# A change to a kernel

A Trainium2 kernel in raw Bass. Each change is traced through the code before it is run; then its result is given, and at the end why.

## The inputs

From the reference program:

~~~python
kernel_name = 'mk_cond_resid_d2_seqx_r4_212a3d'
~~~

The reference program's inputs, by name, type and shape:

~~~text
x: float32 [64, 64, 512]
cond_2048: float32 [64, 512]
L0_cond_W_ih: float32 [512, 1536]
L0_cond_W_hh: float32 [512, 1536]
L0_cond_b_ih: float32 [1536]
L0_cond_b_hh: float32 [1536]
L1_cond_coupling: float32 [512, 512]
L1_cond_bias: float32 [512]
~~~

## The kernel

This version passes the check below.

~~~python
from contextlib import ExitStack
import concourse.bass as bass
from concourse import mybir
P = 128
F32 = mybir.dt.float32
F32R = mybir.dt.float32r
F16 = mybir.dt.float16
I32 = mybir.dt.int32
ALU = mybir.AluOpType
ACT = mybir.ActivationFunctionType
AX = mybir.AxisListType
RED_MAX = bass.bass_isa.ReduceOp.max
DT = 0.01
EPSILON = 0.08
ALPHA = 0.7
BETA = 0.8
CLAMP = 20.0
HALF = DT / 2
DRIFT = HALF * EPSILON
B_STEP = DRIFT * BETA
STAGE_DT = (HALF, HALF, DT, DT / 6)
OWN = (1.0 + HALF, HALF, DT, 1.0 / 3 + DT / 6)
B_MAX = BETA * CLAMP - ALPHA
B_MIN = -BETA * CLAMP - ALPHA
CHUNK = 4
SLOTS = 4
PIECES = 2
MAG_WHH, MAG_COND, MAG_CPL = 0, 1, 2
AHEAD = 10
TANH_SCALE = 2.0 ** 15
def gru_rk4_kernel(nc, x_in, cond_in, wih_in, whh_in, cpl_in, bih_in, bhh_in, bias_in, out):
    T, _, _ = x_in.shape
    K = 4
    B = 64
    KB = K * B
    M3 = 12
    assert T % CHUNK == 0 and T >= 4 * CHUNK
    assert M3 == 3 * CHUNK
    LAST_PIECE = T // CHUNK * M3
    FIRST_PIECES = M3 + 6
    ctx = ExitStack()
    with ctx:
        def sb(name, shape, dt=F32):
            return ctx.enter_context(nc.sbuf_tensor(name, shape, dt))
        def bank(name):
            return ctx.enter_context(nc.psum_tensor(name, [P, 512], F32))
        def sem(name):
            return ctx.enter_context(nc.semaphore(name))
        wih_hi = sb("wih_hi", [P, K, 1536], F32R)
        wih_lo = sb("wih_lo", [P, K, 1536], F32R)
        whh_hi = sb("whh_hi", [P, K, 1536], F16)
        whh_lo = sb("whh_lo", [P, K, 1536], F16)
        cpl_hi = sb("cpl_hi", [P, K, 512], F16)
        cpl_lo = sb("cpl_lo", [P, K, 512], F16)
        whh_raw = sb("whh_raw", [P, K * 1536])
        cpl_raw = sb("cpl_raw", [P, K * 512])
        gi = [sb(f"gi{i}", [P, M3, CHUNK, B]) for i in range(2)]
        ring = sb("ring", [P, SLOTS, KB])
        xs_raw = sb("xs_raw", [P, SLOTS, KB])
        xs_hi = [sb(f"xs_hi{i}", [P, CHUNK, K, B], F32R) for i in range(2)]
        xs_lo = [sb(f"xs_lo{i}", [P, CHUNK, K, B], F32R) for i in range(2)]
        bih = sb("bih", [P, M3])
        bhh = sb("bhh", [P, M3])
        gi_bias = sb("gi_bias", [P, M3])
        rk_bias = sb("rk_bias", [P, K])
        n_bias = sb("n_bias", [P, KB])
        whh_mags = sb("whh_mags", [P, K])
        mags = sb("mags", [P, 3])
        allmags = sb("allmags", [P, 3])
        pow2 = sb("pow2", [P, 3])
        scale = sb("scale", [P, 3])
        gh_scale = sb("gh_scale", [P, 1])
        half_unscale = sb("half_unscale", [P, 1])
        rk_unscale = sb("rk_unscale", [P, 4])
        rk_scale = sb("rk_scale", [P, 1])
        minus_y = sb("minus_y", [P, 3])
        q = sb("q", [P, 4, KB])
        q_raw = sb("q_raw", [P, KB])
        th_hi = sb("th_hi", [P, KB], F16)
        th_lo = sb("th_lo", [P, KB], F16)
        cube = sb("cube", [P, KB])
        base = sb("base", [P, KB])
        q_step = sb("q_step", [P, KB])
        q_sum = sb("q_sum", [P, KB])
        b_state = sb("b_state", [P, KB])
        b_kept = sb("b_kept", [P, KB])
        b_raw = sb("b_raw", [P, KB])
        b_sum = sb("b_sum", [P, 2, KB])
        drive = sb("drive", [P, KB])
        e1_raw = sb("e1_raw", [P, KB])
        e1 = sb("e1", [P, KB])
        h = sb("h", [P, KB])
        h_hi = sb("h_hi", [P, KB], F16)
        h_lo = sb("h_lo", [P, KB], F16)
        rz = sb("rz", [P, 2 * KB])
        n_in = sb("n_in", [P, KB])
        n_gate = sb("n_gate", [P, KB])
        h_minus_n = sb("h_minus_n", [P, KB])
        z_part = sb("z_part", [P, KB])
        ps_rk = [bank(f"ps_rk{i}") for i in range(2)]
        ps_rz = bank("ps_rz")
        ps_n = bank("ps_n")
        ps_gi = [bank(f"ps_gi{i}") for i in range(PIECES)]
        ps_act = bank("ps_act")
        ps_own = bank("ps_own")
        th, sq = ps_act[:, 0:KB], ps_act[:, KB:2 * KB]
        y_b, part = ps_own[:, 0:KB], ps_own[:, KB:2 * KB]
        start_banks = ps_gi + [ps_act] + ps_rk + [ps_n]
        wih_loaded = [sem(f"wih_loaded{k}") for k in range(K)]
        whh_loaded = [sem(f"whh_loaded{k}") for k in range(K)]
        cpl_loaded = sem("cpl_loaded")
        cond_loaded = sem("cond_loaded")
        bias_loaded = sem("bias_loaded")
        x_loaded = [sem(f"x_loaded{i}") for i in range(SLOTS)]
        xs_loaded = [sem(f"xs_loaded{i}") for i in range(SLOTS)]
        stored = [sem(f"stored{i}") for i in range(SLOTS)]
        wih_hi_ready = sem("wih_hi_ready")
        wih_lo_ready = sem("wih_lo_ready")
        mags_ready = sem("mags_ready")
        allmags_ready = sem("allmags_ready")
        consts_ready = sem("consts_ready")
        max_steps = sem("max_steps")
        whh_scaling = sem("whh_scaling")
        cpl_scaling = sem("cpl_scaling")
        whh_hi_ready = sem("whh_hi_ready")
        whh_lo_ready = sem("whh_lo_ready")
        cpl_hi_ready = sem("cpl_hi_ready")
        cpl_lo_ready = sem("cpl_lo_ready")
        gi_bias_ready = sem("gi_bias_ready")
        n_bias_ready = sem("n_bias_ready")
        xs_hi_ready = sem("xs_hi_ready")
        xs_lo_ready = sem("xs_lo_ready")
        gi_summed = sem("gi_summed")
        gi_ready = sem("gi_ready")
        rz_marked = sem("rz_marked")
        rz_seeded = sem("rz_seeded")
        n_seeded = sem("n_seeded")
        rz_summed = sem("rz_summed")
        n_summed = sem("n_summed")
        rz_ready = sem("rz_ready")
        n_rh_ready = sem("n_rh_ready")
        n_in_ready = sem("n_in_ready")
        n_gate_ready = sem("n_gate_ready")
        h_minus_n_ready = sem("h_minus_n_ready")
        z_part_ready = sem("z_part_ready")
        h_ready = sem("h_ready")
        h_hi_ready = sem("h_hi_ready")
        h_lo_ready = sem("h_lo_ready")
        x1_ready = sem("x1_ready")
        drive_ready = sem("drive_ready")
        e1_raw_ready = sem("e1_raw_ready")
        e1_ready = sem("e1_ready")
        e1_seeded = sem("e1_seeded")
        e_seeded = sem("e_seeded")
        rk_summed = sem("rk_summed")
        q_ready = sem("q_ready")
        q_raw_ready = sem("q_raw_ready")
        th_ready = sem("th_ready")
        th_hi_ready = sem("th_hi_ready")
        th_lo_ready = sem("th_lo_ready")
        sq_ready = sem("sq_ready")
        cube_ready = sem("cube_ready")
        base_ready = sem("base_ready")
        q_step_ready = sem("q_step_ready")
        q_sum_ready = sem("q_sum_ready")
        y_ready = sem("y_ready")
        b_mid_ready = sem("b_mid_ready")
        b_sum_ready = sem("b_sum_ready")
        b_kept_ready = sem("b_kept_ready")
        b_raw_ready = sem("b_raw_ready")
        b_ready = sem("b_ready")
        out_ready = sem("out_ready")
        def wait(eng, s, value):
            if value > 0:
                eng.wait_ge(s, value)
        def rounds(u):
            return 16 * (u // SLOTS + 1)
        def piece_bank(g):
            if g < M3:
                return start_banks[g % len(start_banks)], max(0, g - len(start_banks) + 1)
            if g < M3 + PIECES:
                return ps_gi[g % PIECES], g - len(start_banks) + 1
            return ps_gi[g % PIECES], g - PIECES + 1
        def splits_x(t):
            return t + AHEAD < T
        def projects(t):
            return 1 <= t and first_piece(t) < LAST_PIECE
        def first_piece(t):
            return FIRST_PIECES + 3 * (t - 1)
        block = ctx.enter_context(nc.Block())
        @block.sync
        def _(sp):
            for u in range(SLOTS):
                sp.dma_start(ring[:, u, :], x_in[u, :, :]).then_inc(x_loaded[u], 16)
            for k in range(K):
                raw = gi[k // 2][:, :, :, :].rearrange("p m j b -> p (m j b)")
                sp.dma_start(raw[:, k % 2 * 1536:(k % 2 + 1) * 1536], wih_in[:, k, :]).then_inc(wih_loaded[k], 16)
            sp.dma_start(bih[:, :], bih_in).then_inc(bias_loaded, 16)
            sp.dma_start(bhh[:, :], bhh_in).then_inc(bias_loaded, 16)
            sp.dma_start(rk_bias[:, :], bias_in).then_inc(bias_loaded, 16)
            sp.dma_start(q[:, 0, :], cond_in).then_inc(cond_loaded, 16)
            sp.dma_start(h[:, :], cond_in).then_inc(cond_loaded, 16)
            for k in range(K):
                sp.dma_start(whh_raw[:, k * 1536:(k + 1) * 1536], whh_in[:, k * 1536:(k + 1) * 1536]).then_inc(whh_loaded[k], 16)
            for u in range(SLOTS, 2 * SLOTS):
                sp.dma_start(xs_raw[:, u % SLOTS, :], x_in[u, :, :]).then_inc(xs_loaded[u % SLOTS], 16)
            sp.dma_start(cpl_raw[:, :], cpl_in).then_inc(cpl_loaded, 16)
            def refill_xs(u):
                sp.wait_ge(xs_lo_ready, u - SLOTS + 1)
                sp.dma_start(xs_raw[:, u % SLOTS, :], x_in[u, :, :]).then_inc(xs_loaded[u % SLOTS], 16)
            for u in range(2 * SLOTS, AHEAD + SLOTS):
                refill_xs(u)
            def step(t):
                if t + AHEAD + SLOTS < T:
                    refill_xs(t + AHEAD + SLOTS)
                if 1 <= t <= T - SLOTS:
                    slot = (t - 1) % SLOTS
                    sp.wait_ge(stored[slot], rounds(t - 1))
                    sp.dma_start(ring[:, slot, :], x_in[t - 1 + SLOTS, :, :]).then_inc(x_loaded[slot], 16)
                sp.wait_ge(out_ready, t + 1)
                sp.dma_start(out[t, :, :], ring[:, t % SLOTS, :]).then_inc(stored[t % SLOTS], 16)
            for t in range(T):
                step(t)
            for s in stored:
                sp.wait_ge(s, 16 * (T // SLOTS))
        @block.tensor
        def _(pe):
            def product(ps, cols, w_hi, w_lo, w_cols, v_hi, v_lo, done, first=0, end=None, before_lo=None):
                count = 3 * cols * K
                for n in range(first, count if end is None else end):
                    part, r = divmod(n, cols * K)
                    m, k = divmod(r, K)
                    if part == 2 and r == 0 and before_lo is not None:
                        before_lo()
                    w = w_lo if part == 0 else w_hi
                    v = v_lo if part == 2 else v_hi
                    mm = nc.tensor.matmul(ps[:, m * B:(m + 1) * B], w[:, k, w_cols + m * P:w_cols + (m + 1) * P],
                                          v[:, k * B:(k + 1) * B], start=False, stop=(n == count - 1),
                                          skip_group_check=True)
                    if n == count - 1:
                        mm.then_inc(done, 1)
            def coupling(t, s):
                if s == 0:
                    pe.wait_ge(e1_seeded, t + 1)
                else:
                    pe.wait_ge(e_seeded, 3 * t + s)
                pe.wait_ge(th_hi_ready, 4 * t + s + 1)
                product(ps_rk[s % 2], K, cpl_hi, cpl_lo, 0, th_hi, th_lo, rk_summed,
                        before_lo=lambda: pe.wait_ge(th_lo_ready, 4 * t + s + 1))
            def gates_rz(u, first=0, end=None):
                if first == 0:
                    pe.wait_ge(rz_seeded, u + 1)
                    pe.wait_ge(h_hi_ready, u + 1)
                product(ps_rz, 2 * K, whh_hi, whh_lo, 0, h_hi, h_lo, rz_summed, first, end,
                        before_lo=lambda: pe.wait_ge(h_lo_ready, u + 1))
            def gates_n(u):
                pe.wait_ge(n_seeded, u + 1)
                pe.wait_ge(h_lo_ready, u + 1)
                product(ps_n, K, whh_hi, whh_lo, 8 * P, h_hi, h_lo, n_summed)
            def project(first, lo, hi):
                for n in range(lo, hi):
                    i, r = divmod(n, 3 * K)
                    k, part = divmod(r, 3)
                    g = first + i
                    m = g % M3
                    par = g // M3 % 2
                    ps, stored_first = piece_bank(g)
                    if r == 0:
                        pe.wait_ge(gi_ready, stored_first)
                    if part == 2:
                        w, v = wih_lo, xs_hi[par]
                    else:
                        w, v = wih_hi, (xs_hi, xs_lo)[part][par]
                    last = nc.tensor.matmul(ps[:, 0:CHUNK * B].rearrange("p (j b) -> p j b", j=CHUNK),
                                            w[:, k, m * P:(m + 1) * P], v[:, :, k, :],
                                            start=(r == 0), stop=(r == 3 * K - 1))
                    if r == 3 * K - 1:
                        last.then_inc(gi_summed, 1)
            pe.wait_ge(xs_hi_ready, CHUNK)
            pe.wait_ge(wih_hi_ready, 1)
            nc.tensor.matmul(ps_rz[:, :], wih_hi[:, 0, 0:P], xs_hi[0][:, 0:2, :, :].rearrange("p j k b -> p (j k b)"),
                             start=True, stop=True).then_inc(rz_marked, 1)
            pe.wait_ge(xs_lo_ready, CHUNK)
            for k in range(K):
                for part in range(3):
                    if part == 0:
                        pe.wait_ge(wih_hi_ready, k + 1)
                    if part == 2:
                        pe.wait_ge(wih_lo_ready, k + 1)
                    w, v = (wih_lo if part == 2 else wih_hi), (xs_lo[0] if part == 1 else xs_hi[0])
                    for m, ps in enumerate(start_banks):
                        last = nc.tensor.matmul(ps[:, 0:CHUNK * B].rearrange("p (j b) -> p j b", j=CHUNK),
                                                w[:, k, m * P:(m + 1) * P], v[:, :, k, :],
                                                start=(k == 0 and part == 0), stop=(k == K - 1 and part == 2))
                        if k == K - 1 and part == 2:
                            last.then_inc(gi_summed, 1)
            project(len(start_banks), 0, (M3 - len(start_banks)) * 3 * K)
            pe.wait_ge(xs_hi_ready, 2 * CHUNK)
            pe.wait_ge(xs_lo_ready, 2 * CHUNK)
            project(M3, 0, 2 * 3 * K)
            pe.wait_ge(h_hi_ready, 1)
            pe.wait_ge(h_lo_ready, 1)
            pe.wait_ge(rz_seeded, 1)
            pe.wait_ge(n_seeded, 1)
            for part, w, v in ((0, whh_hi, h_hi), (1, whh_hi, h_lo), (2, whh_lo, h_hi)):
                for k in range(K):
                    if part == 0:
                        pe.wait_ge(whh_hi_ready, k + 1)
                    if part == 2:
                        pe.wait_ge(whh_lo_ready, k + 1)
                    for m in range(M3):
                        ps, col = (ps_rz, m) if m < 2 * K else (ps_n, m - 2 * K)
                        last = nc.tensor.matmul(ps[:, col * B:(col + 1) * B], w[:, k, m * P:(m + 1) * P],
                                                v[:, k * B:(k + 1) * B], start=False,
                                                stop=(part == 2 and k == K - 1), skip_group_check=True)
                        if part == 2 and k == K - 1 and m in (2 * K - 1, M3 - 1):
                            last.then_inc(rz_summed if m < 2 * K else n_summed, 1)
            project(M3 + 2, 0, 2 * 3 * K)
            gates_rz(1, 0, 64)
            pe.wait_ge(cpl_lo_ready, K)
            def step(t):
                more_gates = t + 2 < T
                more_pieces = projects(t)
                first = first_piece(t)
                coupling(t, 0)
                if t == 0:
                    gates_rz(1, 64)
                    gates_n(1)
                if more_pieces:
                    pe.wait_ge(xs_hi_ready, CHUNK * ((first + 2) // M3 + 1))
                    pe.wait_ge(xs_lo_ready, CHUNK * ((first + 2) // M3 + 1))
                    project(first, 0, 18)
                coupling(t, 1)
                if t == 0:
                    project(M3 + 4, 0, 2 * 3 * K)
                if more_pieces:
                    project(first, 18, 36)
                coupling(t, 2)
                if more_gates:
                    gates_rz(t + 2, 0, 72)
                coupling(t, 3)
                if more_gates:
                    gates_rz(t + 2, 72)
                    gates_n(t + 2)
            for t in range(T):
                step(t)
        @block.scalar
        def _(act):
            def split_x_hi(u):
                if u < SLOTS:
                    act.wait_ge(x_loaded[u], 16)
                    src = ring
                else:
                    act.wait_ge(xs_loaded[u % SLOTS], rounds(u - SLOTS))
                    src = xs_raw
                if u >= 2 * CHUNK:
                    act.wait_ge(gi_summed, M3 * (u // CHUNK - 1))
                nc.scalar.activation(xs_hi[u // CHUNK % 2][:, u % CHUNK, :, :].rearrange("p k b -> p (k b)"),
                                     src[:, u % SLOTS, :], ACT.Copy).then_inc(xs_hi_ready, 1)
            def store_gi(g):
                act.wait_ge(gi_summed, g + 1)
                m = g % M3
                nc.scalar.activation(gi[g // M3 % 2][:, m, :, :].rearrange("p j b -> p (j b)"),
                                     piece_bank(g)[0][:, 0:CHUNK * B], ACT.Identity,
                                     bias=gi_bias[:, m:m + 1], scale=1.0).then_inc(gi_ready, 1)
            def seed_rz(u):
                act.wait_ge(gi_ready, M3 * (u // CHUNK) + 2 * K)
                act.wait_ge(rz_ready, u) if not (u == 0) else act.wait_ge(rz_marked, 1)
                nc.scalar.activation(ps_rz[:, :].rearrange("p (m b) -> p m b", b=B),
                                     gi[u // CHUNK % 2][:, 0:2 * K, u % CHUNK, :], ACT.Copy,
                                     scale=gh_scale[:, 0:1]).then_inc(rz_seeded, 1)
            def seed_n(u):
                act.wait_ge(n_rh_ready, u) if u else act.wait_ge(gi_ready, M3)
                nc.scalar.activation(ps_n[:, 0:KB], n_bias[:, :], ACT.Copy).then_inc(n_seeded, 1)
            def gate_rz(u):
                act.wait_ge(rz_summed, u + 1)
                nc.scalar.activation(rz[:, :], ps_rz[:, :], ACT.Tanh, scale=half_unscale[:, 0:1]).then_inc(rz_ready, 1)
            def split_h_hi(u):
                act.wait_ge(h_ready, u + 1)
                nc.scalar.activation(h_hi[:, :], h[:, :], ACT.Copy, scale=scale[:, MAG_COND:MAG_COND + 1]).then_inc(h_hi_ready, 1)
            def gate_n(u):
                act.wait_ge(n_in_ready, u + 1)
                nc.scalar.activation(n_gate[:, :], n_in[:, :], ACT.Tanh).then_inc(n_gate_ready, 1)
            def seed_e1(u):
                act.wait_ge(e1_raw_ready, u + 1)
                nc.scalar.activation(ps_rk[0][:, 0:KB], e1_raw[:, :], ACT.Copy, scale=rk_scale[:, 0:1]).then_inc(e1_seeded, 1)
            def scale_e1(u):
                act.wait_ge(e1_raw_ready, u + 1)
                nc.scalar.activation(e1[:, :], e1_raw[:, :], ACT.Copy, scale=rk_scale[:, 0:1]).then_inc(e1_ready, 1)
            def keep_b(t):
                wait(act, b_ready, t)
                nc.scalar.activation(b_kept[:, :], b_state[:, :], ACT.Copy, scale=1.0 - B_STEP / 3).then_inc(b_kept_ready, 1)
            def tanh(t, s):
                wait(act, q_ready, 4 * t + s)
                nc.scalar.activation(th, q[:, s, :], ACT.Tanh).then_inc(th_ready, 1)
            def tanh_hi(t, s):
                act.wait_ge(th_ready, 4 * t + s + 1)
                nc.scalar.activation(th_hi[:, :], th, ACT.Copy, scale=TANH_SCALE).then_inc(th_hi_ready, 1)
            def square(t, s):
                nc.scalar.activation(sq, q[:, s, :], ACT.Square,
                                     scale=(STAGE_DT[s] / 3) ** 0.5).then_inc(sq_ready, 1)
            for u in range(CHUNK):
                split_x_hi(u)
            for k in range(K):
                act.wait_ge(wih_loaded[k], 16)
                raw = gi[k // 2][:, :, :, :].rearrange("p m j b -> p (m j b)")
                nc.scalar.activation(wih_hi[:, k, :], raw[:, k % 2 * 1536:(k % 2 + 1) * 1536],
                                     ACT.Copy).then_inc(wih_hi_ready, 1)
            act.wait_ge(gi_bias_ready, 2)
            act.wait_ge(wih_lo_ready, K)
            for g in range(8):
                store_gi(g)
            for u in range(CHUNK, 2 * CHUNK):
                split_x_hi(u)
            for g in range(8, M3 - 2):
                store_gi(g)
            def split_whh_hi(k):
                nc.scalar.activation(whh_hi[:, k, :], whh_raw[:, k * 1536:(k + 1) * 1536], ACT.Copy,
                                     scale=scale[:, MAG_WHH:MAG_WHH + 1]).then_inc(whh_hi_ready, 1)
            act.wait_ge(whh_scaling, 8)
            split_whh_hi(0)
            split_whh_hi(1)
            for g in range(M3 - 2, M3):
                store_gi(g)
            seed_rz(0)
            act.wait_ge(n_bias_ready, 1)
            seed_n(0)
            split_whh_hi(2)
            split_whh_hi(3)
            for g in range(M3, M3 + 2):
                store_gi(g)
            act.wait_ge(cpl_scaling, 4)
            for k in range(K):
                nc.scalar.activation(cpl_hi[:, k, :], cpl_raw[:, k * 512:(k + 1) * 512], ACT.Copy,
                                     scale=scale[:, MAG_CPL:MAG_CPL + 1]).then_inc(cpl_hi_ready, 1)
            tanh(0, 0)
            tanh_hi(0, 0)
            square(0, 0)
            act.wait_ge(consts_ready, 2)
            keep_b(0)
            gate_rz(0)
            seed_rz(1)
            store_gi(M3 + 2)
            gate_n(0)
            seed_n(1)
            split_h_hi(0)
            seed_e1(0)
            scale_e1(0)
            store_gi(M3 + 3)
            for u in range(2 * CHUNK, AHEAD):
                split_x_hi(u)
            def step(t):
                more_cells = t + 1 < T
                more_gates = t + 2 < T
                more_pieces = projects(t)
                first = first_piece(t)
                if t > 0:
                    tanh(t, 0)
                    tanh_hi(t, 0)
                    square(t, 0)
                if more_cells:
                    gate_rz(t + 1)
                if more_gates:
                    seed_rz(t + 2)
                tanh(t, 1)
                tanh_hi(t, 1)
                square(t, 1)
                if more_cells:
                    gate_n(t + 1)
                if more_pieces:
                    store_gi(first)
                if more_gates:
                    seed_n(t + 2)
                tanh(t, 2)
                tanh_hi(t, 2)
                square(t, 2)
                if more_cells:
                    split_h_hi(t + 1)
                if splits_x(t):
                    split_x_hi(t + AHEAD)
                if t == 0:
                    store_gi(M3 + 4)
                if more_pieces:
                    store_gi(first + 1)
                tanh(t, 3)
                tanh_hi(t, 3)
                square(t, 3)
                if t == 0:
                    store_gi(M3 + 5)
                if more_pieces:
                    store_gi(first + 2)
                if more_cells:
                    keep_b(t + 1)
                    seed_e1(t + 1)
                    scale_e1(t + 1)
            for t in range(T):
                step(t)
        @block.vector
        def _(dve):
            def fma(dst, a, c, b, done, op1=ALU.add):
                nc.vector.scalar_tensor_tensor(out=dst, in0=a, scalar=c, in1=b, op0=ALU.mult, op1=op1).then_inc(done, 1)
            def tt(dst, a, b, op, done):
                nc.vector.tensor_tensor(dst, a, b, op).then_inc(done, 1)
            def cell_n_rh(u):
                dve.wait_ge(n_summed, u + 1)
                dve.wait_ge(rz_ready, u + 1)
                nc.vector.scalar_tensor_tensor(out=part, in0=rz[:, 0:KB], scalar=1.0, in1=ps_n[:, 0:KB],
                                               op0=ALU.add, op1=ALU.mult).then_inc(n_rh_ready, 1)
            def cell_n_in(u):
                dve.wait_ge(n_rh_ready, u + 1)
                dve.wait_ge(gi_ready, M3 * (u // CHUNK + 1))
                fma(n_in[:, :].rearrange("p (m b) -> p m b", b=B), part.rearrange("p (m b) -> p m b", b=B),
                    half_unscale[:, 0:1], gi[u // CHUNK % 2][:, 8:12, u % CHUNK, :], n_in_ready)
            def cell_z(u):
                dve.wait_ge(h_minus_n_ready, u + 1)
                nc.vector.scalar_tensor_tensor(out=z_part[:, :], in0=rz[:, KB:2 * KB], scalar=1.0, in1=h_minus_n[:, :],
                                               op0=ALU.add, op1=ALU.mult).then_inc(z_part_ready, 1)
            def cell_h(u):
                dve.wait_ge(z_part_ready, u + 1)
                fma(h[:, :], z_part[:, :], 0.5, n_gate[:, :], h_ready)
            def split_h_lo(u):
                dve.wait_ge(h_hi_ready, u + 2)
                fma(h_lo[:, :], h[:, :], scale[:, MAG_COND:MAG_COND + 1], h_hi[:, :], h_lo_ready, ALU.subtract)
            for k in range(K):
                dve.wait_ge(wih_hi_ready, k + 1)
                raw = gi[k // 2][:, :, :, :].rearrange("p m j b -> p (m j b)")
                nc.vector.tensor_tensor(wih_lo[:, k, :], raw[:, k % 2 * 1536:(k % 2 + 1) * 1536],
                                        wih_hi[:, k, :].bitcast(F32), ALU.subtract).then_inc(wih_lo_ready, 1)
            dve.wait_ge(bias_loaded, 48)
            nc.vector.tensor_tensor(gi_bias[:, 0:8], bih[:, 0:8], bhh[:, 0:8], ALU.add).then_inc(gi_bias_ready, 1)
            nc.vector.tensor_copy(gi_bias[:, 8:12], bih[:, 8:12]).then_inc(gi_bias_ready, 1)
            nc.vector.tensor_scalar(rk_bias[:, :], rk_bias[:, :], -ALPHA / BETA, None, op0=ALU.add).then_inc(consts_ready, 1)
            dve.wait_ge(cond_loaded, 32)
            nc.vector.tensor_scalar(b_state[:, :], q[:, 0, :], BETA, -ALPHA, op0=ALU.mult, op1=ALU.add).then_inc(consts_ready, 1)
            def largest(dst, src, done):
                nc.vector.tensor_reduce(dst, src, AX.X, ALU.max, apply_absolute_value=True).then_inc(done, 1)
            def powers(lo, hi, done):
                nc.vector.tensor_scalar(pow2[:, lo:hi].bitcast(I32), mags[:, lo:hi].bitcast(I32), 0x7F800000, None,
                                        op0=ALU.bitwise_and).then_inc(done, 1)
                dve.wait_ge(done, 3 if hi - lo > 1 else 2)
                nc.vector.tensor_scalar(pow2[:, lo:hi], pow2[:, lo:hi], 2.0 ** -14, None, op0=ALU.mult).then_inc(done, 1)
                dve.wait_ge(done, 4 if hi - lo > 1 else 3)
                nc.vector.reciprocal(scale[:, lo:hi], pow2[:, lo:hi]).then_inc(done, 1)
            largest(mags[:, MAG_COND:MAG_COND + 1], q[:, 0, :], max_steps)
            for k in range(K):
                dve.wait_ge(whh_loaded[k], 16)
                largest(whh_mags[:, k:k + 1], whh_raw[:, k * 1536:(k + 1) * 1536], max_steps)
            dve.wait_ge(max_steps, 1 + K)
            largest(mags[:, MAG_WHH:MAG_WHH + 1], whh_mags[:, :], mags_ready)
            dve.wait_ge(allmags_ready, 1)
            nc.vector.tensor_scalar(mags[:, MAG_WHH:MAG_WHH + 1], allmags[:, MAG_WHH:MAG_WHH + 1], 2.0 ** -60, None,
                                    op0=ALU.max).then_inc(whh_scaling, 1)
            nc.vector.tensor_scalar(mags[:, MAG_COND:MAG_COND + 1], allmags[:, MAG_COND:MAG_COND + 1], 1.0, None,
                                    op0=ALU.max).then_inc(whh_scaling, 1)
            dve.wait_ge(whh_scaling, 2)
            powers(MAG_WHH, MAG_COND + 1, whh_scaling)
            dve.wait_ge(whh_scaling, 5)
            nc.vector.tensor_tensor(gh_scale[:, :], scale[:, MAG_WHH:MAG_WHH + 1], scale[:, MAG_COND:MAG_COND + 1],
                                    ALU.mult).then_inc(whh_scaling, 1)
            nc.vector.tensor_tensor(half_unscale[:, :], pow2[:, MAG_WHH:MAG_WHH + 1], pow2[:, MAG_COND:MAG_COND + 1],
                                    ALU.mult).then_inc(whh_scaling, 1)
            dve.wait_ge(whh_scaling, 7)
            nc.vector.tensor_scalar(half_unscale[:, :], half_unscale[:, :], 0.5, None, op0=ALU.mult).then_inc(whh_scaling, 1)
            nc.vector.tensor_scalar(h_hi[:, :], h[:, :], scale[:, MAG_COND:MAG_COND + 1], None, op0=ALU.mult).then_inc(h_hi_ready, 1)
            nc.vector.tensor_scalar(n_bias[:, :].rearrange("p (m b) -> p m b", b=B),
                                    bhh[:, 8:12].unsqueeze(2).broadcast_to([P, K, B]), gh_scale[:, 0:1], None,
                                    op0=ALU.mult).then_inc(n_bias_ready, 1)
            split_h_lo(-1)
            dve.wait_ge(cpl_loaded, 16)
            largest(mags[:, MAG_CPL:MAG_CPL + 1], cpl_raw[:, :], mags_ready)
            def split_whh_lo(k):
                dve.wait_ge(whh_hi_ready, k + 1)
                fma(whh_lo[:, k, :], whh_raw[:, k * 1536:(k + 1) * 1536], scale[:, MAG_WHH:MAG_WHH + 1], whh_hi[:, k, :],
                    whh_lo_ready, ALU.subtract)
            split_whh_lo(0)
            split_whh_lo(1)
            dve.wait_ge(allmags_ready, 2)
            nc.vector.tensor_scalar(mags[:, MAG_CPL:MAG_CPL + 1], allmags[:, MAG_CPL:MAG_CPL + 1], 2.0 ** -60, None,
                                    op0=ALU.max).then_inc(cpl_scaling, 1)
            dve.wait_ge(cpl_scaling, 1)
            powers(MAG_CPL, MAG_CPL + 1, cpl_scaling)
            split_whh_lo(2)
            split_whh_lo(3)
            dve.wait_ge(cpl_scaling, 4)
            nc.vector.tensor_scalar(rk_scale[:, :], scale[:, MAG_CPL:MAG_CPL + 1], TANH_SCALE, None,
                                    op0=ALU.mult).then_inc(cpl_scaling, 1)
            for s in range(4):
                nc.vector.tensor_scalar(rk_unscale[:, s:s + 1], pow2[:, MAG_CPL:MAG_CPL + 1], STAGE_DT[s] / TANH_SCALE, None,
                                        op0=ALU.mult).then_inc(cpl_scaling, 1)
            dve.wait_ge(cpl_scaling, 5)
            for s in range(3):
                nc.vector.tensor_scalar(minus_y[:, s:s + 1], rk_scale[:, :], -DRIFT * (1, 1, 2)[s], None,
                                        op0=ALU.mult).then_inc(cpl_scaling, 1)
            def split_cpl_lo(k):
                dve.wait_ge(cpl_hi_ready, k + 1)
                fma(cpl_lo[:, k, :], cpl_raw[:, k * 512:(k + 1) * 512], scale[:, MAG_CPL:MAG_CPL + 1], cpl_hi[:, k, :],
                    cpl_lo_ready, ALU.subtract)
            def split_tanh_lo(t, s):
                dve.wait_ge(th_hi_ready, 4 * t + s + 1)
                dve.wait_ge(sq_ready, 4 * t + s + 1)
                fma(th_lo[:, :], th, TANH_SCALE, th_hi[:, :], th_lo_ready, ALU.subtract)
            def stage_cube(t, s):
                dve.wait_ge(sq_ready, 4 * t + s + 1)
                if s == 1:
                    dve.wait_ge(n_in_ready, min(t + 2, T))
                nc.vector.scalar_tensor_tensor(out=cube[:, :] if s == 0 else part, in0=sq, scalar=-OWN[s], in1=q[:, s, :],
                                               op0=ALU.add, op1=ALU.mult).then_inc(cube_ready, 1)
            def stage_base(t, s):
                dve.wait_ge(cube_ready, 4 * t + s + 1)
                if s < 3:
                    tt(base[:, :], q[:, 0, :], part, ALU.subtract, base_ready)
                else:
                    dve.wait_ge(q_sum_ready, t + 1)
                    fma(base[:, :], q_sum[:, :], 1.0 / 3, part, base_ready, ALU.subtract)
            def stage_q(t, s):
                dve.wait_ge(rk_summed, 4 * t + s + 1)
                if s == 0:
                    dve.wait_ge(cube_ready, 4 * t + 1)
                    fma(q[:, 1, :], ps_rk[0][:, 0:KB], rk_unscale[:, 0:1], cube[:, :], q_ready, ALU.subtract)
                elif s < 3:
                    dve.wait_ge(base_ready, 3 * t + s)
                    fma(q[:, s + 1, :], ps_rk[s % 2][:, 0:KB], rk_unscale[:, s:s + 1], base[:, :], q_ready)
                else:
                    dve.wait_ge(base_ready, 3 * t + 3)
                    fma(q_raw[:, :], ps_rk[1][:, 0:KB], rk_unscale[:, 3:4], base[:, :], q_raw_ready)
            def clip_q(t):
                dve.wait_ge(q_raw_ready, t + 1)
                nc.vector.tensor_scalar(q[:, 0, :], q_raw[:, :], -CLAMP, CLAMP, op0=ALU.max, op1=ALU.min).then_inc(q_ready, 1)
            def stage_y(t, s):
                wait(dve, q_ready, 4 * t + s)
                if s == 0:
                    wait(dve, b_ready, t)
                    wait(dve, b_raw_ready, t)
                    tt(y_b, q[:, 0, :], b_state[:, :], ALU.subtract, y_ready)
                else:
                    dve.wait_ge(b_mid_ready, 2 * t + s)
                    tt(y_b, q[:, s, :], y_b, ALU.subtract, y_ready)
            def stage_b(t, s):
                dve.wait_ge(e_seeded, 3 * t + s + 1)
                dve.wait_ge(b_sum_ready, 3 * t + s + 1)
                fma(y_b, y_b, B_STEP, b_state[:, :], b_mid_ready)
            def seed_e(t, s):
                dve.wait_ge(y_ready, 3 * t + s)
                dve.wait_ge(e1_ready, t + 1)
                fma(ps_rk[s % 2][:, 0:KB], y_b, minus_y[:, s - 1:s], e1[:, :], e_seeded)
            def start_e(u):
                dve.wait_ge(drive_ready, u + 1)
                wait(dve, b_ready, u)
                fma(e1_raw[:, :], b_state[:, :], -1.0 / BETA, drive[:, :], e1_raw_ready)
            def sum_b(t, s):
                dve.wait_ge(y_ready, 3 * t + s + 1)
                if s == 0:
                    dve.wait_ge(b_kept_ready, t + 1)
                    fma(b_sum[:, 0, :], y_b, B_STEP / 3, b_kept[:, :], b_sum_ready)
                elif s == 1:
                    dve.wait_ge(b_sum_ready, 3 * t + 1)
                    fma(b_sum[:, 1, :], y_b, 2.0 * B_STEP / 3, b_sum[:, 0, :], b_sum_ready)
                else:
                    dve.wait_ge(b_sum_ready, 3 * t + 2)
                    dve.wait_ge(e_seeded, 3 * t + 3)
                    fma(y_b, y_b, (2.0 - 2.0 * B_STEP) * B_STEP / 3, b_sum[:, 1, :], b_sum_ready)
            def end_q_sum(t):
                dve.wait_ge(q_step_ready, t + 1)
                dve.wait_ge(q_ready, 4 * t + 2)
                fma(q_sum[:, :], q[:, 2, :], 2.0, q_step[:, :], q_sum_ready)
            def end_b(t):
                dve.wait_ge(b_sum_ready, 3 * t + 3)
                dve.wait_ge(q_ready, 4 * t + 3)
                fma(b_raw[:, :], q[:, 3, :], B_STEP / 3, y_b, b_raw_ready)
            def clip_b(t):
                dve.wait_ge(b_raw_ready, t + 1)
                nc.vector.tensor_scalar(b_state[:, :], b_raw[:, :], B_MIN, B_MAX, op0=ALU.max, op1=ALU.min).then_inc(b_ready, 1)
            split_cpl_lo(0)
            split_tanh_lo(0, 0)
            stage_cube(0, 0)
            cell_n_rh(0)
            split_cpl_lo(1)
            cell_n_in(0)
            split_cpl_lo(2)
            dve.wait_ge(n_gate_ready, 1)
            tt(h_minus_n[:, :], h[:, :], n_gate[:, :], ALU.subtract, h_minus_n_ready)
            split_cpl_lo(3)
            cell_z(0)
            stage_y(0, 0)
            cell_h(0)
            dve.wait_ge(x_loaded[0], 16)
            dve.wait_ge(xs_lo_ready, 1)
            dve.wait_ge(h_ready, 1)
            tt(ring[:, 0, :], ring[:, 0, :], h[:, :], ALU.add, x1_ready)
            dve.wait_ge(x1_ready, 1)
            tt(drive[:, :].rearrange("p (k b) -> p k b", b=B), ring[:, 0, :].rearrange("p (k b) -> p k b", b=B),
               rk_bias[:, :].unsqueeze(2).broadcast_to([P, K, B]), ALU.add, drive_ready)
            start_e(0)
            split_h_lo(0)
            def step(t):
                more_cells = t + 1 < T
                if t > 0:
                    stage_y(t, 0)
                seed_e(t, 1)
                sum_b(t, 0)
                if t > 0:
                    split_tanh_lo(t, 0)
                    stage_cube(t, 0)
                if more_cells:
                    cell_n_rh(t + 1)
                stage_b(t, 0)
                stage_q(t, 0)
                if more_cells:
                    cell_n_in(t + 1)
                stage_y(t, 1)
                seed_e(t, 2)
                split_tanh_lo(t, 1)
                stage_cube(t, 1)
                sum_b(t, 1)
                stage_base(t, 1)
                if more_cells:
                    cell_z(t + 1)
                stage_b(t, 1)
                stage_q(t, 1)
                if more_cells:
                    cell_h(t + 1)
                stage_y(t, 2)
                seed_e(t, 3)
                split_tanh_lo(t, 2)
                stage_cube(t, 2)
                sum_b(t, 2)
                stage_base(t, 2)
                if more_cells:
                    split_h_lo(t + 1)
                stage_q(t, 2)
                end_q_sum(t)
                end_b(t)
                split_tanh_lo(t, 3)
                stage_cube(t, 3)
                clip_b(t)
                stage_base(t, 3)
                if more_cells:
                    start_e(t + 1)
                stage_q(t, 3)
                clip_q(t)
            for t in range(T):
                step(t)
        @block.gpsimd
        def _(pool):
            def add(dst, a, b, done):
                nc.gpsimd.tensor_tensor(dst, a, b, ALU.add).then_inc(done, 1)
            def subtract(dst, a, b, done):
                nc.gpsimd.tensor_tensor(dst, a, b, ALU.subtract).then_inc(done, 1)
            def split_x_lo(u):
                pool.wait_ge(xs_hi_ready, u + 1)
                half = u // CHUNK % 2
                src = ring if u < SLOTS else xs_raw
                subtract(xs_lo[half][:, u % CHUNK, :, :].rearrange("p k b -> p (k b)"), src[:, u % SLOTS, :],
                         xs_hi[half][:, u % CHUNK, :, :].rearrange("p k b -> p (k b)").bitcast(F32), xs_lo_ready)
            def cell_d(u):
                pool.wait_ge(n_gate_ready, u + 1)
                wait(pool, h_ready, u)
                subtract(h_minus_n[:, :], h[:, :], n_gate[:, :], h_minus_n_ready)
            def cell_x1(u):
                pool.wait_ge(x_loaded[u % SLOTS], rounds(u))
                pool.wait_ge(h_ready, u + 1)
                add(ring[:, u % SLOTS, :], ring[:, u % SLOTS, :], h[:, :], x1_ready)
            def cell_drive(u):
                pool.wait_ge(x1_ready, u + 1)
                add(drive[:, :].rearrange("p (k b) -> p k b", b=B), ring[:, u % SLOTS, :].rearrange("p (k b) -> p k b", b=B),
                    rk_bias[:, :].unsqueeze(2).broadcast_to([P, K, B]), drive_ready)
            def add_out(t):
                pool.wait_ge(q_ready, 4 * t + 4)
                add(ring[:, t % SLOTS, :], ring[:, t % SLOTS, :], q[:, 0, :], out_ready)
            def step_q(t):
                pool.wait_ge(q_ready, 4 * t + 1)
                subtract(q_step[:, :], q[:, 1, :], q[:, 0, :], q_step_ready)
            for u in range(CHUNK):
                split_x_lo(u)
            pool.wait_ge(mags_ready, 1)
            nc.gpsimd.partition_all_reduce(allmags[:, 0:MAG_CPL], mags[:, 0:MAG_CPL], P, RED_MAX).then_inc(allmags_ready, 1)
            for u in range(CHUNK, 2 * CHUNK):
                split_x_lo(u)
            pool.wait_ge(mags_ready, 2)
            nc.gpsimd.partition_all_reduce(allmags[:, MAG_CPL:MAG_CPL + 1], mags[:, MAG_CPL:MAG_CPL + 1], P,
                                           RED_MAX).then_inc(allmags_ready, 1)
            for u in range(2 * CHUNK, AHEAD):
                split_x_lo(u)
            def step(t):
                more_cells = t + 1 < T
                if t >= 1:
                    pool.wait_ge(y_ready, 3 * t + 1)
                    add_out(t - 1)
                step_q(t)
                if more_cells:
                    cell_d(t + 1)
                    cell_x1(t + 1)
                if splits_x(t):
                    pool.wait_ge(h_lo_ready, t + 3)
                    split_x_lo(t + AHEAD)
                if more_cells:
                    cell_drive(t + 1)
            for t in range(T):
                step(t)
            add_out(T - 1)
def kernel(x, cond_2048, L0_cond_W_ih, L0_cond_W_hh, L0_cond_b_ih, L0_cond_b_hh, L1_cond_coupling, L1_cond_bias):
    import numpy as np
    import concourse.bacc as bacc
    from concourse.bass_utils import run_bass_kernel_spmd
    x, cond, wih, whh, bih, bhh, cpl, bias = (np.asarray(a) for a in (
        x, cond_2048, L0_cond_W_ih, L0_cond_W_hh, L0_cond_b_ih, L0_cond_b_hh, L1_cond_coupling, L1_cond_bias))
    NB, T, D = x.shape
    K = D // 128
    def rows(w):
        return np.ascontiguousarray(w.reshape(K, 128, -1).transpose(1, 0, 2))
    arrays = {
        "x": np.ascontiguousarray(x.reshape(NB, T, K, 128).transpose(1, 3, 2, 0)).reshape(T, 128, K * NB),
        "cond": rows(cond.T).reshape(128, K * NB),
        "wih": rows(wih),
        "whh": rows(whh).reshape(128, K * 3 * D),
        "cpl": rows(cpl.T).reshape(128, K * D),
        "bih": np.ascontiguousarray(bih.reshape(-1, 128).T),
        "bhh": np.ascontiguousarray(bhh.reshape(-1, 128).T),
        "bias": np.ascontiguousarray(bias.reshape(-1, 128).T),
    }
    nc = bacc.Bacc("TRN2", target_bir_lowering=False, num_devices=1)
    args = [nc.dram_tensor(n + "_in", a.shape, mybir.dt.from_np(a.dtype), kind="ExternalInput").ap() for n, a in arrays.items()]
    out = nc.dram_tensor("out", (T, 128, K * NB), F32, kind="ExternalOutput").ap()
    gru_rk4_kernel(nc, *args, out)
    r = run_bass_kernel_spmd(nc, [{n + "_in": a for n, a in arrays.items()}], core_ids=[0])
    got = r.results[0]["out"].reshape(T, 128, K, NB).transpose(3, 0, 2, 1).reshape(NB, T, D)
    return np.ascontiguousarray(got)
~~~

## The check

Each version is built for the chip and then run in the instruction-level simulator with its race detector on. The run must end, and the outputs must be finite and agree with the reference within bounds. A version can fail by a data race, a semaphore race, a deadlock, NaN or inf, wrong values, a read of memory that it has not written, or a refusal by the build. The simulator fills memory that was never written with NaN and refuses most reads of bytes that still belong to an earlier tile.

## Change 1, to the kernel above

~~~diff
--- before.py
+++ after.py
@@ -97,6 +97,8 @@
         n_gate = sb("n_gate", [P, KB])
         h_minus_n = sb("h_minus_n", [P, KB])
         z_part = sb("z_part", [P, KB])
+        z_gate = sb("z_gate", [P, KB])
+        half = sb("half", [P, 1])
         ps_rk = [bank(f"ps_rk{i}") for i in range(2)]
         ps_rz = bank("ps_rz")
         ps_n = bank("ps_n")
@@ -143,6 +145,8 @@
         n_gate_ready = sem("n_gate_ready")
         h_minus_n_ready = sem("h_minus_n_ready")
         z_part_ready = sem("z_part_ready")
+        z_gate_ready = sem("z_gate_ready")
+        half_ready = sem("half_ready")
         h_ready = sem("h_ready")
         h_hi_ready = sem("h_hi_ready")
         h_lo_ready = sem("h_lo_ready")
@@ -381,6 +385,11 @@
             def gate_n(u):
                 act.wait_ge(n_in_ready, u + 1)
                 nc.scalar.activation(n_gate[:, :], n_in[:, :], ACT.Tanh).then_inc(n_gate_ready, 1)
+            def gate_z(u):
+                act.wait_ge(rz_ready, u + 1)
+                wait(act, z_part_ready, u)
+                nc.scalar.activation(z_gate[:, :], rz[:, KB:2 * KB], ACT.Identity, bias=half[:, 0:1],
+                                     scale=0.5).then_inc(z_gate_ready, 1)
             def seed_e1(u):
                 act.wait_ge(e1_raw_ready, u + 1)
                 nc.scalar.activation(ps_rk[0][:, 0:KB], e1_raw[:, :], ACT.Copy, scale=rk_scale[:, 0:1]).then_inc(e1_seeded, 1)
@@ -437,6 +446,7 @@
             tanh_hi(0, 0)
             square(0, 0)
             act.wait_ge(consts_ready, 2)
+            act.wait_ge(half_ready, 1)
             keep_b(0)
             gate_rz(0)
             seed_rz(1)
@@ -467,6 +477,7 @@
                 square(t, 1)
                 if more_cells:
                     gate_n(t + 1)
+                    gate_z(t + 1)
                 if more_pieces:
                     store_gi(first)
                 if more_gates:
@@ -532,6 +543,7 @@
             nc.vector.tensor_scalar(rk_bias[:, :], rk_bias[:, :], -ALPHA / BETA, None, op0=ALU.add).then_inc(consts_ready, 1)
             dve.wait_ge(cond_loaded, 32)
             nc.vector.tensor_scalar(b_state[:, :], q[:, 0, :], BETA, -ALPHA, op0=ALU.mult, op1=ALU.add).then_inc(consts_ready, 1)
+            nc.vector.tensor_scalar(half[:, :], rk_bias[:, 0:1], 0.0, 0.5, op0=ALU.mult, op1=ALU.add).then_inc(half_ready, 1)
             def largest(dst, src, done):
                 nc.vector.tensor_reduce(dst, src, AX.X, ALU.max, apply_absolute_value=True).then_inc(done, 1)
             def powers(lo, hi, done):
@@ -713,12 +725,8 @@
                 stage_cube(t, 1)
                 sum_b(t, 1)
                 stage_base(t, 1)
-                if more_cells:
-                    cell_z(t + 1)
                 stage_b(t, 1)
                 stage_q(t, 1)
-                if more_cells:
-                    cell_h(t + 1)
                 stage_y(t, 2)
                 seed_e(t, 3)
                 split_tanh_lo(t, 2)
@@ -756,6 +764,14 @@
                 pool.wait_ge(n_gate_ready, u + 1)
                 wait(pool, h_ready, u)
                 subtract(h_minus_n[:, :], h[:, :], n_gate[:, :], h_minus_n_ready)
+            def cell_z(u):
+                pool.wait_ge(z_gate_ready, u)
+                pool.wait_ge(h_minus_n_ready, u + 1)
+                nc.gpsimd.tensor_tensor(z_part[:, :], z_gate[:, :], h_minus_n[:, :], ALU.mult).then_inc(z_part_ready, 1)
+            def cell_h(u):
+                pool.wait_ge(z_part_ready, u + 1)
+                pool.wait_ge(h_lo_ready, u + 1)
+                add(h[:, :], z_part[:, :], n_gate[:, :], h_ready)
             def cell_x1(u):
                 pool.wait_ge(x_loaded[u % SLOTS], rounds(u))
                 pool.wait_ge(h_ready, u + 1)
@@ -789,6 +805,8 @@
                 step_q(t)
                 if more_cells:
                     cell_d(t + 1)
+                    cell_z(t + 1)
+                    cell_h(t + 1)
                     cell_x1(t + 1)
                 if splits_x(t):
                     pool.wait_ge(h_lo_ready, t + 3)
~~~

### Trace

**Step 1. The hunks.**
- Allocations: SBUF `z_gate` [P, 256] and `half` [P, 1].
- Semaphores: `z_gate_ready` and `half_ready`.
- ACT `gate_z(u)`: reads `rz[:, KB:2*KB]` and `half`, writes `z_gate`; waits `rz_ready`, `z_part_ready`.
- ACT preamble: `act.wait_ge(half_ready, 1)`.
- ACT step: `gate_z(t + 1)` after `gate_n(t + 1)`.
- DVE preamble: one `tensor_scalar` reads `rk_bias[:, 0:1]` and writes `half`.
- DVE step: `cell_z(t+1)` and `cell_h(t+1)` are removed; `cell_z(0)` and `cell_h(0)` stay.
- Pool: new `cell_z`, `cell_h`, called between `cell_d` and `cell_x1`.

**Step 2. Space and operands.** Growth is 1024 + 4 bytes per partition, small. The Pool operands are all SBUF, elementwise fp32. `gate_z` uses `ACT.Identity` with a [P, 1] bias and an immediate scale, a form that the Trainium skill's ScalarE page gives. No refusal is visible.

**Step 3. Arithmetic.** The old pair gave `(rz+1)*(h-n)`, then `0.5*z_part + n`. The new one gives `z_gate = 0.5*rz + 0.5`, `z_part = z_gate*(h-n)`, `h = z_part + n`. These are equal up to rounding. Cell 0 keeps the DVE pair with its own 0.5 factor, so the two forms do not mix in one cell.

**Step 4. Counts.** `gate_z` runs for u = 1..T-1, so after `gate_z(u)` `z_gate_ready` is u; Pool waits `z_gate_ready, u`. At u=1 that is 1, at u=5 it is 5, at T-1 it is T-1. `z_part_ready` is 1 from DVE `cell_z(0)`, then u+1 from Pool. Can the two engines' increments mix? Pool `cell_z(1)` needs `z_gate_ready` 1, whose ACT producer waited `z_part_ready, 1`. They are ordered. `h_ready`: `cell_d(1)` waits `h_ready, 1`, from DVE, before Pool adds its own. Ordered too.

**Step 5. Can the waits form a cycle?** At t=0, ACT `gate_z(1)` needs `rz_ready` 2, from its own `gate_rz(1)`, and `z_part_ready` 1, from the DVE preamble. Pool `cell_h(1)` needs `h_lo_ready` 2, from `split_h_lo(0)` in the DVE preamble. ACT `split_h_hi(1)` needs `h_ready` 2 from Pool; DVE `split_h_lo(1)` needs `h_hi_ready` 3. At a middle t, `cell_h(t+1)` needs `h_lo_ready` t+2, from `split_h_lo(t)` in step t-1. On the last trip with a cell, t = T-2, the same holds. Every edge points backward in program order, so nothing waits in a ring.

**Step 6. Overwriting `h` from Pool.** Readers of the old `h` at u:
- `split_h_lo(u-1)` raises `h_lo_ready` to u+1, which `cell_h` waits for.
- `split_h_hi(u-1)` is covered because that split waited `h_hi_ready, u + 1`.
- `cell_d(u)` is covered by `h_minus_n_ready, u + 1`.
- `cell_x1(u-1)` is covered by `cell_drive(u-1)`'s `x1_ready, u`; for u=1 DVE waited `x1_ready, 1` before `split_h_lo(0)`.

**Step 7. Reuse of the other buffers.** `z_gate` is rewritten after `z_part_ready, u`, so after `cell_z(u-1)`. `h_minus_n` is rewritten by `cell_d(u)` after `h_ready, u`, which follows `z_part_ready, u`. `z_part` is rewritten after that same `h_ready`. `rz` is rewritten by `gate_rz(u+1)`; ACT's `split_h_hi(u)` came first and waited `h_ready, u + 1`, which descends from `z_gate_ready` u. `n_gate` is rewritten by `gate_n(u+1)` after the same wait, so both Pool reads are done.

**Step 8. Waits lost with the DVE blocks.** DVE lost `h_minus_n_ready, t+2` and `z_part_ready, t+2`. Between there and `split_h_lo(t+1)` it writes `y_b`, `q[:, 2]`, `ps_rk[1]`, `th_lo`, `part` and `base`. `q[:, 2]` was read by ACT in step t-1, covered by `sq_ready` there; the bank and `th_lo` by `rk_summed` in `stage_q(t, 1)`. `n_in` at the next trip is covered through `split_h_lo`, which follows `h_ready` and `n_gate_ready`. Pool lost knowledge of DVE through `h_ready`: does `cell_drive(t+1)` still follow `start_e(t)`'s read of `drive`? ACT `seed_e1(t)` waited `e1_raw_ready, t+1` before `gate_n(t+1)`, and `cell_d` waits that gate. It does.

**Step 9. The write of `half`.** The queue on DVE reads:
`nc.vector.tensor_scalar(rk_bias[:, :], rk_bias[:, :], -ALPHA / BETA, ...).then_inc(consts_ready, 1)`
`dve.wait_ge(cond_loaded, 32)`
`nc.vector.tensor_scalar(b_state[:, :], ...).then_inc(consts_ready, 1)`
`nc.vector.tensor_scalar(half[:, :], rk_bias[:, 0:1], 0.0, 0.5, ...)`.
Is the read of `rk_bias[:, 0:1]` ordered after the in-place write two instructions earlier? The write signals `consts_ready` 1. DVE waits that nowhere. The wait between is on `cond_loaded`, raised only by sync's DMAs, which wait for nothing here. So no semaphore joins writer and reader.

**Step 10. Does DVE queue order close it?** The Trainium skill's VectorE page says the pipeline drain is not a visibility fence and a same-engine read-after-write is not safe without a semaphore; it also reports that one intervening DVE op removed the stale read in its measurement. Here `b_state` intervenes, so silicon would probably read the new value. That is a measurement, not an edge between the two accesses.

The rest of the kernel shows how such pairs are ordered: `dve.wait_ge(cpl_scaling, 5)` precedes `minus_y` with four DVE ops after `rk_scale`'s write; `dve.wait_ge(e_seeded, 3 * t + 3)` guards `y_b` with two ops between; the other reads of `rk_bias` and `b_state` come after `n_gate_ready, 1`, which descends from ACT's `consts_ready, 2`. The `half` read alone precedes any such chain.

**Step 11. Could it show as values?** The factor is 0.0, so a finite `rk_bias`, old or new, gives 0.5; its DMA landed under `bias_loaded, 48`. No NaN follows. `half` itself reaches ACT through `half_ready, 1`.

**Step 12. Forecast.** The moved cell update is ordered throughout, in counts and in overwrites. The one open access is the DVE read of `rk_bias[:, 0:1]` after an unawaited DVE write. It occurs on every run, in the preamble, and the race detector should report it although the value would be right. A pass remains possible if the detector accepts in-order DVE execution across an intervening instruction. The forecast is a data race.

Verdict before the run: it fails with a data race (chance of passing: 22 in 100).

### Result

The version failed with a data race.

~~~text
RaceCondition: Single-core race (core 0)
READ(rk_bias) without proper synchronization with prior op WRITE(rk_bias) which is DVE instruction #7, but this READ is only synchronized with DVE instructions through #0.
Prior Instruction I-28821 : DVE TensorScalarPtr out=[dt.float32@rk_bias_set:[[4, 128], [1, 4]]] in=[dt.float32@rk_bias_set:[[4, 128], [1, 4]], -0.8749999999999999] op0=AluOpType.add reverse0=False op1=AluOpType.bypass reverse1=False apply_transpose=False is_tensor_scalar_addr=False is_scalar_tensor_tensor=False is_tensor_tensor_scan=False negate_second_output=False  update:S[consts_ready]++1
Current Instruction I-28824 : DVE TensorScalarPtr out=[dt.float32@half_set:[[1, 128], [1, 1]]] in=[dt.float32@rk_bias_set:[[4, 128], [1, 1]], 0, 0.5] op0=AluOpType.mult reverse0=False op1=AluOpType.add reverse1=False apply_transpose=False is_tensor_scalar_addr=False is_scalar_tensor_tensor=False is_tensor_tensor_scan=False negate_second_output=False  update:S[half_ready]++1
~~~

## Trying a fix

Step 9 found it: prior DVE instruction #7 writes `rk_bias` and raises `consts_ready`; the new `half` instruction reads it, synchronized only through #0. The DVE queue must wait for that write. Waiting for `consts_ready` 2 just before the read counts both preceding increments exactly.

~~~diff
--- before.py
+++ after.py
@@ -544,4 +544,5 @@
             dve.wait_ge(cond_loaded, 32)
             nc.vector.tensor_scalar(b_state[:, :], q[:, 0, :], BETA, -ALPHA, op0=ALU.mult, op1=ALU.add).then_inc(consts_ready, 1)
+            dve.wait_ge(consts_ready, 2)
             nc.vector.tensor_scalar(half[:, :], rk_bias[:, 0:1], 0.0, 0.5, op0=ALU.mult, op1=ALU.add).then_inc(half_ready, 1)
             def largest(dst, src, done):
~~~

Both increments of `consts_ready` come from DVE instructions queued before the wait, so it can be met and it joins the `rk_bias` write to the read. No count changes. The remaining risk is a second race in the moved cell update that this preamble fault hid; the waits for `h_lo_ready`, `z_part_ready` and `h_ready` appear to cover its overwrites, so a pass is likely. Chance of passing: 92 in 100.

The patched version passed the check.

The patched version passed, so the simulator finds no race left at the `half` read and no fault in the moved Pool update; it was not run on a chip. The wait cures the fault and keeps the whole change. It orders slightly more than needed: `consts_ready` 1 already counts the `rk_bias` write, while 2 also holds DVE for the `b_state` write. No other place needs mending.

## Why change 1 failed

The deciding rule is the race detector's, and the Trainium skill's VectorE page agrees: queue order and the drain do not make a same-engine read-after-write safe. Before the change, the first DVE read of `rk_bias` after the in-place write was the one for `drive`, behind `dve.wait_ge(n_gate_ready, 1)`.

A chip would likely be unharmed: the 0.0 factor hides which finite value is read, and the `b_state` write intervenes. A chip was not run.

The trace in hindsight. Step 9 decided it, and step 10 rightly refused to let queue order or the intervening op close the pair. Recounted: `cpl_scaling` reaches 5 at `rk_scale`, with four `rk_unscale` ops before the wait; `split_h_lo(u-1)` brings `h_lo_ready` to u+1; `split_h_lo(1)` needs `h_hi_ready` 3. One clause of step 10 is too wide: the other reads of `rk_bias` and `b_state` on DVE come after `n_gate_ready, 1`, but ACT's `keep_b(0)` reads `b_state` before `gate_n(0)` raises it, behind `act.wait_ge(consts_ready, 2)` itself. The forecast does not rest on it.

The failing run settles step 12's doubt whether the detector accepts in-order DVE execution across an intervening instruction: it does not. The patched version passes, which agrees with steps 4 to 8 on the moved cell update. No second fault was named.

To carry over. When a VectorE instruction reads a tensor that an earlier VectorE instruction wrote, look for an explicit drain between them, or a wait that descends from the completion of that write, or of a VectorE instruction queued after it; a wait on a DMA that descends from neither, an instruction in between, or a factor of 0.0 does not order the read.
